# Transformer layer: a top-4 mixture-of-experts feed-forward, multi-head causal attention, then the feed-forward again

A Trainium2 kernel in raw Bass, and a series of changes to it. Each change is traced through the code, then its result is given.

`constants` builds identities and a mask; `project` normalises the tokens in 8 chunks of 512, forms queries, keys and values on PE in three passes over high and low halves, and cuts queries and keys into three BF16 parts that `sp` stores to the DRAM tensor `parts`. `Rows` loads those parts back, four heads at a time, into `q_rows` and `k_rows`. `attention` runs 4 batches of 4 quads: PE makes scores, DVE takes maxima, ACT exponentiates, Pool masks and sums heads, and `o_ps` collects the weighted values. `ffn` runs 16 experts per chunk with weights staged in groups of two. Each phase is a block with one program for each engine it uses; counted semaphores order the engines and the DMAs, several of them started above zero to mark buffers that begin free.

## The inputs

The reference program's inputs, by name, type and shape:

~~~text
L0_attn_x: float32 [4, 1024, 256]
L0_attn_WQ: float32 [256, 256]
L0_attn_bQ: float32 [256]
L0_attn_WK: float32 [256, 256]
L0_attn_bK: float32 [256]
L0_attn_WV: float32 [256, 256]
L0_attn_bV: float32 [256]
L0_attn_WO: float32 [16, 256]
L0_attn_bO: float32 [256]
L0_ffn_gate_w: float32 [16, 256]
L0_ffn_w1: float32 [16, 256, 128]
L0_ffn_w3: float32 [16, 256, 128]
L0_ffn_w2: float32 [16, 128, 256]
~~~

## The kernel

This version passes the check below. Parts that the changes do not touch are left out, as marked.

~~~python
from contextlib import ExitStack
import concourse.bass as bass
from concourse import mybir
F32 = mybir.dt.float32
F32R = mybir.dt.float32r
BF16 = mybir.dt.bfloat16
ALU = mybir.AluOpType
ACT = mybir.ActivationFunctionType
AX = mybir.AxisListType
P = 128
B, S, D = 4, 1024, 256
TOKENS = B * S
TILES = TOKENS // P
KT = D // P
CHUNK_TILES = 4
CHUNK = CHUNK_TILES * P
CHUNKS = TOKENS // CHUNK
E, TOP_K, INTER = 16, 4, 128
EPAD = 32
WCOLS = 2 * KT * INTER + D
WGROUP = 2
H, DH = 16, 16
QUAD = 4
QUADS = H // QUAD
QT = S // P
HALF = 512
EPS = 1e-5
EULER = 2.718281828459045
NEG = -1.0e30
Q_PART = [0, 0, 1, 0, 2, 1]
K_PART = [0, 1, 0, 2, 0, 1]
SROWS = DH * len(Q_PART)
MROWS = 2
class Steps:
    def __init__(self, eng, sem):
        self.eng, self.sem, self.n, self.base = eng, sem, 0, 0
# ... lines 37 to 43 left out
class Norm:
    def __init__(self, nc, ctx, name):
        def sb(n, shape, dt):
            return ctx.enter_context(nc.sbuf_tensor(f"{name}_{n}", shape, dt))
        def sem(n):
            return ctx.enter_context(nc.semaphore(f"{name}_{n}"))
# ... lines 50 to 60 left out
        self.turned = ctx.enter_context(nc.psum_tensor(f"{name}_turned", [P, 2, HALF], F32))
# ... lines 62 to 68 left out
    def vector_stats(self, dve, steps, x_res, c, tiles):
# ... lines 70 to 76 left out
        steps.then(ins)
        dve.tensor_scalar(self.veps[:, :], self.mv[:, :, 1], EPS, None, ALU.add).then_inc(self.veps_ready, 1)
    def pool_start(self, pool):
        pool.memset(self.power[:, :], -0.5).then_inc(self.root_ready, 1)
        pool.wait_ge(self.root_ready, 1)
# ... lines 82 to 103 left out
    def scalar_start(self, act):
        act.sem_inc(self.xt_ready, 2)
    def scalar_copy(self, act, j, k):
        act.wait_ge(self.turned_ready, k * CHUNK_TILES + j + 1)
        act.activation(self.xt[:, :, j * P:(j + 1) * P],
                       self.turned[:, j % 2, 0:KT * P].rearrange("p (h t) -> p h t", h=KT),
                       ACT.Copy).then_inc(self.xt_ready, 1)
    def scalar_hi(self, act, k, par):
        act.wait_ge(self.xt_ready, (k + 1) * CHUNK_TILES + 2)
        act.activation(self.xt_hi[:, bass.ds(par, 1), :, :], self.xt[:, :, :].rearrange("p (a h) t -> p a h t", a=1),
                       ACT.Copy).then_inc(self.hi_ready, 1)
    def vector_lo(self, dve, k, par):
        dve.wait_ge(self.hi_ready, k + 1)
        dve.tensor_tensor(self.xt_lo[:, bass.ds(par, 1), :, :], self.xt[:, :, :].rearrange("p (a h) t -> p a h t", a=1),
                          self.xt_hi[:, bass.ds(par, 1), :, :].bitcast(F32), ALU.subtract).then_inc(self.lo_ready, 1)
def three_passes(pe, out, a_hi, a_lo, b_hi, b_lo, first, last):
    pe.matmul(out, a_hi, b_hi, start=first, stop=False)
    pe.matmul(out, a_lo, b_hi, start=False, stop=False)
    return pe.matmul(out, a_hi, b_lo, start=False, stop=last)
def ffn(nc, name, x_in, x_res, ident, gate_w, w1, w3, w2, out):
    with ExitStack() as ctx:
        def sb(n, shape, dt):
            return ctx.enter_context(nc.sbuf_tensor(f"{name}_{n}", shape, dt))
        def ps(n, shape):
            return ctx.enter_context(nc.psum_tensor(f"{name}_{n}", shape, F32))
        def sem(n):
            return ctx.enter_context(nc.semaphore(f"{name}_{n}"))
# ... lines 131 to 183 left out
        def _(sp):
            def load_weights(g):
                if g >= 2:
                    sp.wait_ge(w_lo_ready, g - 1)
                n = KT * INTER
                for i, w in enumerate((w1, w3)):
                    for e in range(WGROUP):
                        sp.dma_start(w_stage[:, g % 2, e, i * n:(i + 1) * n].rearrange("p (k i) -> p k i", k=KT),
                                     w[g * WGROUP + e].rearrange("(k p) i -> p k i", p=P)).then_inc(w_loaded[g % 2], 16)
                es = slice(g * WGROUP, (g + 1) * WGROUP)
                sp.dma_start(w_stage[:, g % 2, :, 2 * n:], w2[es].rearrange("e p d -> p e d")).then_inc(w_loaded[g % 2], 16)
            sp.dma_start(gate_rows[:, :], gate_w).then_inc(gate_loaded, 16)
            if x_in is not None:
                x_view = x_in.rearrange("b (c j p) d -> (b c) p j d", p=P, j=CHUNK_TILES)
                sp.dma_start(x_res[:, 0:CHUNK_TILES, :], x_view[0]).then_inc(x_loaded[0], 16)
            load_weights(0)
            load_weights(1)
            if x_in is not None:
                for c in range(1, CHUNKS):
                    sp.dma_start(x_res[:, c * CHUNK_TILES:(c + 1) * CHUNK_TILES, :], x_view[c]).then_inc(x_loaded[c], 16)
            for g in range(2, E // WGROUP):
                load_weights(g)
            if out is not None:
                out_view = out.rearrange("b (c j p) d -> (b c) p j d", p=P, j=CHUNK_TILES)
                for c in range(CHUNKS):
                    sp.wait_ge(o_free[0], E * (c + 1) + 1)
                    sp.wait_ge(o_free[1], E * (c + 1) + 1)
                    sp.dma_start(out_view[c], x_res[:, c * CHUNK_TILES:(c + 1) * CHUNK_TILES, :]).then_inc(stored, 16)
                sp.wait_ge(stored, 16 * CHUNKS)
        @block.gpsimd
        def _(pool):
            norm.pool_start(pool)
            pool.memset(euler[:, :], EULER).then_inc(expo_ready, 1)
            pool.wait_ge(expo_ready, 1)
            norm.pool_root(pool, 0)
            with pool.Fori(1, CHUNKS) as k:
                norm.pool_root(pool, k)
                pool.wait_ge(shift_ready, k + 1)
                pool.tensor_tensor(expo[:, :, :].rearrange("p j e -> p (j e)"), euler[:, :],
                                   shifted[:, :, :].rearrange("p j e -> p (j e)"), ALU.pow).then_inc(expo_ready, 1)
        @block.scalar
        def _(act):
            norm.scalar_start(act)
            act.sem_inc(g_free, 2)
            def prepare(k, par, e):
                if 3 <= e < 3 + CHUNK_TILES:
                    norm.scalar_copy(act, e - 3, k)
                if e == 7:
                    norm.scalar_hi(act, k, par)
                if e == 9:
                    act.wait_ge(logit_turned, k + 1)
                    act.activation(logit_t[:, :], norm.turned[:, 0, 0:P], ACT.Copy).then_inc(logit_copied, 1)
            def expert(n, par):
                act.wait_ge(g_ready, n + 1)
                act.wait_ge(u_free, n + 1)
                act.activation(silu[:, par, :], g_ps[:, par, :], ACT.Silu).then_inc(g_free, 1)
                act.wait_ge(u_free, n + 3)
                act.wait_ge(o_ready[1], n + 1)
                act.activation(act_hi[:, par, :], act_f[:, par, :], ACT.Copy).then_inc(act_hi_ready, 1)
            def cut_weights(g):
                act.wait_ge(w_loaded[g % 2], 16 * w_dmas * (g // 2 + 1))
                act.activation(w_hi[:, g * WGROUP:(g + 1) * WGROUP, :], w_stage[:, g % 2, :, :],
                               ACT.Copy).then_inc(w_hi_ready, 1)
            cut_weights(0)
            for e in range(E):
                prepare(0, 0, e)
            act.wait_ge(shift_ready, 1)
            act.activation(expo[:, :, :], shifted[:, :, :], ACT.Exp).then_inc(first_expo_ready, 1)
            cut_weights(1)
            def chunk(c, prep, first=False):
                for e in range(E):
                    expert(c * E + e, e % 2)
                    if first and e % WGROUP == 0 and e // WGROUP + 2 < E // WGROUP:
                        cut_weights(e // WGROUP + 2)
                    if prep:
                        prepare(c + 1, (c + 1) % 2, e)
            chunk(0, True, True)
            with act.Fori(1, CHUNKS - 1) as c:
                chunk(c, True)
            chunk(CHUNKS - 1, False)
        @block.vector
        def _(dve):
# ... lines 266 to 317 left out
            def add_half(n, c, par, e, half):
                dve.wait_ge(o_ready[half], n + 3)
                dve.wait_ge(o_free[half], n + 1)
                for j in (2 * half, 2 * half + 1):
                    xs = x_res[:, bass.ds(c * CHUNK_TILES + j, 1), :]
                    ins = dve.scalar_tensor_tensor(
                        xs, o_ps[:, half, (j % 2) * D:(j % 2 + 1) * D].rearrange("p (a d) -> p a d", a=1),
                        score[:, bass.ds(par, 1), j, e:e + 1].rearrange("p a b -> p (a b)"),
                        xs, ALU.mult, ALU.add)
                ins.then_inc(o_free[half], 1)
            def expert(n, par, before):
                dve.wait_ge(g_free, n + 3)
                dve.wait_ge(u_ready, n + 1)
                dve.tensor_tensor(act_f[:, par, :], u_ps[:, par, :], silu[:, par, :], ALU.mult).then_inc(u_free, 1)
                if before is not None:
                    add_half(*before, 0)
                dve.wait_ge(act_hi_ready, n + 1)
                dve.wait_ge(o_ready[1], n + 1)
                dve.tensor_tensor(act_lo[:, par, :], act_f[:, par, :], act_hi[:, par, :].bitcast(F32),
                                  ALU.subtract).then_inc(act_lo_ready, 1)
                if before is not None:
                    add_half(*before, 1)
            def cut_weights(g):
                dve.wait_ge(w_hi_ready, g + 1)
                gs = slice(g * WGROUP, (g + 1) * WGROUP)
                dve.tensor_tensor(w_lo[:, gs, :], w_stage[:, g % 2, :, :], w_hi[:, gs, :].bitcast(F32),
                                  ALU.subtract).then_inc(w_lo_ready, 1)
            if x_in is not None:
                dve.wait_ge(x_loaded[0], 16)
            for e in range(E - 1):
                if e == 2:
                    dve.wait_ge(gate_turned, 1)
                    dve.tensor_copy(gate_t[:, :, 0:E],
                                    norm.turned[:, 0, 0:KT * E].rearrange("p (h e) -> p h e", h=KT)).then_inc(gate_ready, 1)
                if e == 8:
                    cut_weights(0)
                prepare(0, 0, e)
            dve.wait_ge(first_expo_ready, 1)
            weigh_experts(0)
            cut_weights(1)
            def chunk(c, first, prep):
                at = steps.n
                for e in range(E):
                    n = c * E + e
                    if e:
                        before = (n - 1, c, c % 2, e - 1)
                    else:
                        before = None if first else (n - 1, c - 1, (c + 1) % 2, E - 1)
                    expert(n, e % 2, before)
                    if first and e % WGROUP == 0 and e // WGROUP + 2 < E // WGROUP:
                        cut_weights(e // WGROUP + 2)
                    if first and e == 0 and x_in is not None:
                        for i in range(1, CHUNKS):
                            dve.wait_ge(x_loaded[i], 16)
                    if prep:
                        prepare(c + 1, (c + 1) % 2, e)
# ... lines 374 to 385 left out
        def _(pe):
# ... lines 387 to 389 left out
            for h in range(KT):
                ins = pe.transpose(norm.turned[:, 0, h * E:(h + 1) * E], gate_rows[:, h * P:(h + 1) * P], ident[0:E, 0:E])
            ins.then_inc(gate_turned, 1)
            pe.wait_ge(gate_ready, 1)
            def prepare(k, e):
                if 3 <= e < 3 + CHUNK_TILES:
# ... lines 396 to 403 left out
                if e == 10:
                    pe.wait_ge(logit_copied, k + 1)
                    pe.transpose(norm.turned[:, 1, 0:P], logit_t[:, :], ident[:, :]).then_inc(logit_ready, 1)
            def up(n, par, xpar, e, c):
                pe.wait_ge(w_hi_ready, e // WGROUP + 1)
                pe.wait_ge(w_lo_ready, e // WGROUP + 1)
                pe.wait_ge(norm.hi_ready, c + 1)
# ... lines 411 to 432 left out
            def chunk(c, first, prep):
                for e in range(E):
                    n = c * E + e
                    up(n, e % 2, c % 2, e, c)
                    if e or not first:
                        down(n - 1, (e + 1) % 2, (e + E - 1) % E)
                    if prep:
                        prepare(c + 1, e)
            chunk(0, True, True)
            with pe.Fori(1, CHUNKS - 1) as c:
                chunk(c, False, True)
            chunk(CHUNKS - 1, False, False)
            down(CHUNKS * E - 1, (E - 1) % 2, E - 1)
class Rows:
    def __init__(self, nc, ctx, parts):
        self.nc, self.parts = nc, parts
        self.q = [ctx.enter_context(nc.sbuf_tensor(f"q_rows{q}", [P, QUAD, S], BF16)) for q in range(QUADS)]
        self.k = [ctx.enter_context(nc.sbuf_tensor(f"k_rows{q}", [P, QUAD, S], BF16)) for q in range(QUADS)]
        self.loaded = [ctx.enter_context(nc.semaphore(f"qk_loaded{q}")) for q in range(QUADS)]
        self.load_dmas = len(K_PART) + len(Q_PART)
        self.load_incs = 16 * self.load_dmas
    def load(self, sp, b, q, which):
        for g in which:
            rows, i, order = (self.k, 1, K_PART) if g < len(K_PART) else (self.q, 0, Q_PART)
            g %= len(K_PART)
            src = self.parts[i, order[g], q * QUAD * DH:(q + 1) * QUAD * DH, bass.ds(b * S, S)]
            sp.dma_start(rows[q][g * DH:(g + 1) * DH, :, :],
                         src.rearrange("(h d) t -> d h t", d=DH)).then_inc(self.loaded[q], 16)
def project(nc, x_res, v_res, ident, weights, biases, parts, rows):
    with ExitStack() as ctx:
        def sb(n, shape, dt):
            return ctx.enter_context(nc.sbuf_tensor(f"proj_{n}", shape, dt))
        def sem(n):
            return ctx.enter_context(nc.semaphore(f"proj_{n}"))
        norm = Norm(nc, ctx, "proj_norm")
        w_stage = sb("w_stage", [P, 3, KT, D], F32)
        w_hi = sb("w_hi", [P, 3, KT, D], F32R)
        w_lo = sb("w_lo", [P, 3, KT, D], F32R)
        bias_cols = sb("bias_cols", [P, 2, KT], F32)
        bias_v = sb("bias_v", [P, 2, D], F32)
        whole = sb("whole", [P, 4, CHUNK], F32)
        rest = sb("rest", [P, 4, CHUNK], F32)
        cut = sb("cut", [P, 4, 3, CHUNK], BF16)
        qk_ps = ctx.enter_context(nc.psum_tensor("proj_qk_ps", [P, 4, HALF], F32))
        v_ps = ctx.enter_context(nc.psum_tensor("proj_v_ps", [P, 2, HALF], F32))
# ... lines 478 to 486 left out
        third_ready = sem("third_ready")
        stored = [sem(f"stored{i}") for i in range(4)]
        v_ready = sem("v_ready")
        v_free = sem("v_free")
        loads = 3 + 2 + 2
        block = ctx.enter_context(nc.Block())
        @block.sync
        def _(sp):
            for i, w in enumerate(weights):
                sp.dma_start(w_stage[:, i, :, :], w.rearrange("(k p) n -> p k n", p=P)).then_inc(loaded, 16)
            with nc.allow_non_contiguous_dma(reason="two columns of biases"):
                for i in range(2):
                    sp.dma_start(bias_cols[:, i, :], biases[i].rearrange("(k p) -> p k", p=P)).then_inc(loaded, 16)
            for i in range(2):
                sp.dma_start(bias_v[:, i, :], biases[2].rearrange("(a d) -> a d", a=1).broadcast_to([P, D])).then_inc(loaded, 16)
            def store(c, load=None):
                for i in range(4):
                    if load is not None and i:
                        rows.load(sp, 0, load, range(4 * i - 4, 4 * i))
                    sp.wait_ge(third_ready, c * 4 + i + 5)
                    sp.dma_start(parts[i // 2, :, (i % 2) * P:(i % 2 + 1) * P, bass.ds(c * CHUNK, CHUNK)]
                                 .rearrange("r p t -> p r t"), cut[:, i, :, :]).then_inc(stored[i], 16)
            first = S // CHUNK
            for c in range(first):
                store(c)
            for i in range(4):
                sp.wait_ge(stored[i], 16 * (first + 1))
            for c in range(first, first + QUADS):
                store(c, c - first)
            with sp.Fori(first + QUADS, CHUNKS) as c:
                store(c)
            for done in stored:
                sp.wait_ge(done, 16 * (CHUNKS + 1))
        @block.scalar
        def _(act):
            norm.scalar_start(act)
            for done in stored:
                act.sem_inc(done, 16)
            act.sem_inc(first_ready, 4)
            def second(c, i):
                act.wait_ge(rest_ready, c * 4 + i + 5)
                act.activation(cut[:, i, 1, :], rest[:, i, :], ACT.Copy).then_inc(second_ready, 1)
            def take(c, par, more):
                for i in range(4):
                    n = c * 4 + i
                    act.wait_ge(qk_ready, n + 1)
                    act.wait_ge(rest_ready, n + 1)
                    act.activation(whole[:, i, :], qk_ps[:, i, :], ACT.Identity,
                                   bias=bias_cols[:, i // 2, i % 2:i % 2 + 1]).then_inc(whole_ready, 1)
                    act.wait_ge(stored[i], 16 * (c + 1))
                    act.activation(cut[:, i, 0, :], qk_ps[:, i, :], ACT.Identity,
                                   bias=bias_cols[:, i // 2, i % 2:i % 2 + 1]).then_inc(first_ready, 1)
                    if more and i < 2:
                        norm.scalar_copy(act, 2 * i, c + 1)
                        norm.scalar_copy(act, 2 * i + 1, c + 1)
                    if more and i == 1:
                        norm.scalar_hi(act, c + 1, par)
                    if i:
                        second(c, i - 1)
                second(c, 3)
            act.wait_ge(loaded, 16 * loads)
            act.activation(w_hi[:, :, :, :], w_stage[:, :, :, :], ACT.Copy).then_inc(w_hi_ready, 1)
            for j in range(CHUNK_TILES):
                norm.scalar_copy(act, j, 0)
            norm.scalar_hi(act, 0, 0)
            with act.Fori(0, CHUNKS - 1) as c:
                take(c, (c + 1) % 2, True)
            take(CHUNKS - 1, None, False)
        @block.gpsimd
        def _(pool):
            norm.pool_start(pool)
            norm.pool_root(pool, 0)
            norm.pool_root(pool, 1)
            pool.sem_inc(rest_ready, 4)
            def take(c, norms):
                for i in range(4):
                    if norms and i == 2:
                        norm.pool_root(pool, c + 2)
                    n = c * 4 + i
                    pool.wait_ge(whole_ready, n + 1)
                    pool.wait_ge(first_ready, n + 5)
                    pool.wait_ge(third_ready, n + 1)
                    pool.tensor_tensor(rest[:, i, :], whole[:, i, :], cut[:, i, 0, :],
                                       ALU.subtract).then_inc(rest_ready, 1)
            with pool.Fori(0, CHUNKS - 2) as c:
                take(c, True)
            for c in (CHUNKS - 2, CHUNKS - 1):
                take(c, False)
        @block.vector
        def _(dve):
            steps = Steps(dve, steps_sem)
            dve.sem_inc(v_free, 2)
            dve.memset(v_res[:, :, :, DH:DH + 1], 1.0)
            def stats(k):
                norm.vector_stats(dve, steps, x_res, k, range(CHUNK_TILES))
            def apply(k):
                norm.vector_rstd(dve, steps, k)
                norm.vector_apply(dve, x_res, k, range(CHUNK_TILES))
            def third(c, i):
                dve.wait_ge(second_ready, c * 4 + i + 1)
                dve.tensor_tensor(cut[:, i, 2, :], rest[:, i, :], cut[:, i, 1, :],
                                  ALU.subtract).then_inc(third_ready, 1)
            def take_values(c, v):
                dve.wait_ge(v_ready, c * 2 + v + 1)
                dve.tensor_tensor(v_res[:, bass.ds(c * CHUNK_TILES + 2 * v, 2), :, 0:DH],
                                  v_ps[:, v, :].rearrange("p (j h d) -> p j h d", j=2, h=H),
                                  bias_v[:, :, :].rearrange("p j (h d) -> p j h d", h=H),
                                  ALU.add).then_inc(v_free, 1)
            dve.sem_inc(third_ready, 4)
            stats(0)
            apply(0)
            per = steps.n
            dve.wait_ge(w_hi_ready, 1)
            dve.tensor_tensor(w_lo[:, :, :, :].rearrange("p i k n -> p (i k n)"),
                              w_stage[:, :, :, :].rearrange("p i k n -> p (i k n)"),
                              w_hi[:, :, :, :].bitcast(F32).rearrange("p i k n -> p (i k n)"),
                              ALU.subtract).then_inc(w_lo_ready, 1)
            norm.vector_lo(dve, 0, 0)
            stats(1)
            apply(1)
            def chunk(c, par, split, norms):
                if norms:
                    stats(c + 2)
                third(c, 0)
                if split:
                    norm.vector_lo(dve, c + 1, par)
                third(c, 1)
                if norms:
                    apply(c + 2)
                take_values(c, 0)
                third(c, 2)
                take_values(c, 1)
                third(c, 3)
            with dve.Fori(0, CHUNKS - 2) as c:
                steps.base = c * per
                chunk(c, (c + 1) % 2, True, True)
                assert steps.n == 3 * per
            chunk(CHUNKS - 2, (CHUNKS - 1) % 2, True, False)
            chunk(CHUNKS - 1, None, False, False)
        @block.tensor
        def _(pe):
            def project_chunk(c, more):
                pe.wait_ge(norm.hi_ready, c + 1)
                pe.wait_ge(norm.lo_ready, c + 1)
                xt = [[t[:, bass.ds(c % 2, 1), h, :].rearrange("p a t -> p (a t)") for t in (norm.xt_hi, norm.xt_lo)]
                      for h in range(KT)]
                for i in range(4):
                    pe.wait_ge(first_ready, c * 4 + i + 1)
                    for h in range(KT):
                        ws = slice((i % 2) * P, (i % 2 + 1) * P)
                        ins = three_passes(pe, qk_ps[:, i, :], w_hi[:, i // 2, h, ws], w_lo[:, i // 2, h, ws],
                                           xt[h][0], xt[h][1], h == 0, h == KT - 1)
                    ins.then_inc(qk_ready, 1)
                    if more and i < 2:
                        norm.tensor_turn(pe, ident, 2 * i, c + 1)
                        norm.tensor_turn(pe, ident, 2 * i + 1, c + 1)
            def values(c, par):
                for v in range(2):
                    pe.wait_ge(v_free, c * 2 + v + 1)
                    for j in (2 * v, 2 * v + 1):
                        ts = slice(j * P, (j + 1) * P)
                        for h in range(KT):
                            ins = three_passes(pe, v_ps[:, v, (j % 2) * D:(j % 2 + 1) * D],
                                               norm.xt_hi[:, par, h, ts], norm.xt_lo[:, par, h, ts],
                                               w_hi[:, 2, h, :], w_lo[:, 2, h, :], h == 0, h == KT - 1)
                    ins.then_inc(v_ready, 1)
            for j in range(CHUNK_TILES):
                norm.tensor_turn(pe, ident, j, 0)
            pe.wait_ge(w_hi_ready, 1)
            pe.wait_ge(w_lo_ready, 1)
            with pe.Fori(0, CHUNKS // 2 - 1) as pair:
                for par in range(2):
                    project_chunk(pair * 2 + par, True)
                    values(pair * 2 + par, par)
            for c in (CHUNKS - 2, CHUNKS - 1):
                project_chunk(c, c < CHUNKS - 1)
                values(c, c % 2)
def attention(nc, x_res, v_res, ident, ident_b, mask_qk, wo, bo, rows):
    with ExitStack() as ctx:
        def sb(n, shape, dt):
            return ctx.enter_context(nc.sbuf_tensor(f"attn_{n}", shape, dt))
        def ps(n, shape):
            return ctx.enter_context(nc.psum_tensor(f"attn_{n}", shape, F32))
        def sem(n):
            return ctx.enter_context(nc.semaphore(f"attn_{n}"))
        q_rows, k_rows, qk_loaded = rows.q, rows.k, rows.loaded
        v_now = sb("v_now", [P, QUADS, QT, QUAD * (DH + 1)], F32)
        PROB = [0, 1, 2, 0, 1, 2, 3, 4]
# ... lines 675 to 727 left out
        AHEAD = 16
# ... lines 729 to 732 left out
        QUARTER = HALF // 2
# ... lines 734 to 736 left out
        WEIGH = [(6, 7, 8, 9), (10, 11, 12, 13), (14, 15, 16), (17, 18, 19), (20, 21), (22, 23), (24,), (25,)]
        LEAD = 12
        COPY_AT, TURN_AT, INVERT_AT, OUTPUT_AT = 3, 6, 7, 10
# ... lines 740 to 750 left out
            def take(self):
                bank, number = (self.odd + self.n) % 2, self.base + self.n
                self.n += 1
                return bank, number
            def sequence(self, b):
                self.base, self.n, self.odd = a_first + b * a_seq, 0, a_first % 2
        def b_place(b, q, n, first=False):
            at = q * b_unit + n - 1 + (n > TURN_AT) + (first and n <= TURN_AT)
            return at % 2, b * QUADS * b_unit + at
        def b_place_values(b, q, more):
            at = (q + 1) * b_unit + (TURN_AT if more else -1)
            return at % 2, b * QUADS * b_unit + at
        @block.sync
        def _(sp):
            def load_max(u, q):
                sp.wait_ge(max_cut, u + 1)
                for r in range(MROWS):
                    sp.dma_start(q_rows[q][SROWS + r:SROWS + r + 1, :, :].rearrange("p h (t c) -> p (h t) c", c=P),
                                 max_parts[:, r, :]).then_inc(max_loaded, 16)
            sp.wait_ge(wo_zeroed, 1)
            sp.wait_ge(o_zeroed, 1)
            for j in range(QT // 2):
                sp.dma_start(wo_block[32 * j:32 * j + DH, j, :], wo).then_inc(wo_loaded, 16)
                sp.dma_start(wo_block[32 * j + DH:32 * j + DH + 1, j, :], bo.rearrange("(a d) -> a d", a=1)).then_inc(wo_loaded, 16)
            load_max(0, 0)
            def sequence(b, last):
                for q in range(QUADS):
                    if not last or q < QUADS - 1:
                        load_max(b * QUADS + q + 1, (q + 1) % QUADS)
                    if not last:
                        sp.wait_ge(b_ready, b_place(b, q, steps_n - 1)[1] + 1)
                        rows.load(sp, b + 1, q, range(rows.load_dmas))
            with sp.Fori(0, B - 1) as b:
                sequence(b, False)
            sequence(B - 1, True)
        @block.gpsimd
        def _(pool):
            steps = Steps(pool, pool_steps_sem)
            pool.sem_inc(z_turned, 1)
            pool.sem_inc(values_taken, 1)
            pool.memset(wo_block[:, :, :], 0.0).then_inc(wo_zeroed, 1)
            pool.wait_ge(wo_zeroed, 1)
            for q in range(QUADS):
                ins = pool.memset(k_rows[q][SROWS:SROWS + MROWS, :, :], 1.0)
            ins.then_inc(ones_ready, 1)
            pool.wait_ge(ones_ready, 1)
            def copy(b, q):
                pool.tensor_copy(v_now[:, q, :, :],
                                 v_res[:, bass.ds(b * QT, QT), q * QUAD:(q + 1) * QUAD, :]
                                 .rearrange("p t h d -> p t (h d)")).then_inc(v_copied, 1)
            def head_sum(b, q):
                pool.wait_ge(inv_ready, b * QUADS + q + 1)
                ins = pool.tensor_tensor(weighted[:, :, :, :], values[:, :, :, 0:DH],
                                         inv[:, :, :, :].broadcast_to([P, QT, QUAD, DH]), ALU.mult)
                ins.then_inc(values_taken, 1)
                pool.wait_ge(values_taken, b * QUADS + q + 2)
# ... lines 807 to 817 left out
            def clear_masked(b, q, kt, first=False):
# ... lines 819 to 822 left out
                pool.affine_select(out=blocks, in_=blocks, compare_op=ALU.is_ge, fill=0.0, base=0,
                                   pattern=[[0, QUAD], [1, P]], channel_multiplier=-1).then_inc(masked, 1)
            for q in range(QUADS):
                copy(0, q)
            steps.then(pool.memset(z[:, :, :], 0.0))
            steps.then(pool.memset(z[:, :, DH:DH + 1], float(H)))
            def sequence(b, last):
                for q in range(QUADS):
                    more = not last or q < QUADS - 1
                    for kt in range(lead_kts, QT):
                        clear_masked(b, q, kt)
                    if more:
                        clear_masked(b, q + 1, 0)
                    if not last:
                        pool.wait_ge(pv_ready, (b * QUADS + q + 1) * QT + QT)
                        copy(b + 1, q)
                    head_sum(b, q)
                    if more:
                        for kt in range(1, lead_kts):
                            clear_masked(b, q + 1, kt)
            for kt in range(lead_kts):
                clear_masked(0, 0, kt, True)
            at = steps.n
            per = 2 + 3 * (QUADS - 2) + 2
            with pool.Fori(0, B - 1) as b:
                steps.base = b * per
                sequence(b, False)
                assert steps.n - at == per, (steps.n - at, per)
            steps.base = (B - 2) * per
            sequence(B - 1, True)
        @block.scalar
        def _(act):
            act.sem_inc(b_free, 2)
            act.sem_inc(o_copied, 1)
            act.wait_ge(wo_zeroed, 1)
            act.activation(o_ps[:, :], wo_block[:, :, :].rearrange("p j d -> p (j d)"), ACT.Copy).then_inc(o_zeroed, 1)
            def exponentials(b, q, n, first=False):
                kt, h, heads = slots[n]
                b, q = b + q // QUADS, q % QUADS
                slot, number = b_place(b, q, n, first)
                act.wait_ge(b_ready, number + 1)
                if h == 0:
                    before = max((k for k in range(kt) if PROB[k] == PROB[kt]), default=None)
                    if before is None:
                        before = max(k for k in range(QT) if PROB[k] == PROB[kt]) - QT
                    act.wait_ge(pv_ready, (b * QUADS + q) * QT + before + 1 + QT)
                at = kt * P if heads == 1 else 0
                act.activation(prob[PROB[kt]][:, h:h + heads, prob_at(kt, kt * P):prob_at(kt, S)],
                               b_ps[:, slot, :].rearrange("p (h t) -> p h t", h=heads)[:, :, at:at + S - kt * P],
                               ACT.Exp, scale=float(DH) ** -0.5).then_inc(b_free, 1)
            def finish(b, q, n, more):
                u = b * QUADS + q
                if n == COPY_AT:
                    act.wait_ge(pv_ready, (u + 1) * QT + QT)
                    act.activation(o_sb[:, :], o_ps[:, :], ACT.Copy).then_inc(o_copied, 1)
                if n == TURN_AT:
                    slot, number = b_place_values(b, q, more)
                    act.wait_ge(b_ready, number + 1)
                    act.wait_ge(values_taken, u + 1)
                    act.activation(values[:, :, :, :],
                                   b_ps[:, slot, :].rearrange("p (t h r) -> p t h r", t=QT, h=QUAD)[:, :, :, 0:DH + 1],
                                   ACT.Copy).then_inc(b_free, 1)
            def sequence(b, last):
                for q in range(QUADS):
                    more = not last or q < QUADS - 1
                    for n in range(LEAD, steps_n):
                        exponentials(b, q, n)
                    for n in range(LEAD):
                        if more:
                            exponentials(b, q + 1, n)
                        finish(b, q, n, more)
            for n in range(LEAD):
                exponentials(0, 0, n, True)
            with act.Fori(0, B - 1) as b:
                sequence(b, False)
            sequence(B - 1, True)
        @block.vector
        def _(dve):
            steps = Steps(dve, steps_sem)
            ring = Ring()
            dve.sem_inc(a_free, 2)
            def query_maxima(item, q):
                qt, first, keys, _, h, heads = item
                bank, number = ring.take()
                dve.wait_ge(a_ready, number + 1)
                dst = max_b[:, q % 2, h:h + heads, qt - QT // 2] if first else max_a[:, q % 2, h:h + heads, qt]
                dve.tensor_reduce(dst, a_ps[:, bank, 0:heads * keys].rearrange("p (h k) -> p h k", h=heads),
                                  AX.X, ALU.max).then_inc(a_free, 1)
            def join_maxima(q):
                dve.wait_ge(a_free, ring.base + ring.n + 2)
                dve.tensor_tensor(max_a[:, q % 2, :, QT // 2:], max_a[:, q % 2, :, QT // 2:], max_b[:, q % 2, :, :],
                                  ALU.max).then_inc(max_ready, 1)
            def cut_maxima():
                bank, number = ring.take()
                dve.wait_ge(a_ready, number + 1)
                ins = dve.tensor_scalar(neg_max[:, :], a_ps[0:QUAD * QT, bank, 0:P], -1.0, None, ALU.mult)
                ins.then_inc(a_free, 1)
                dve.wait_ge(a_free, number + 3)
                steps.then(dve.tensor_copy(max_parts[:, 0, :], neg_max[:, :]))
                dve.tensor_tensor(max_parts[:, 1, :], neg_max[:, :], max_parts[:, 0, :], ALU.subtract).then_inc(max_cut, 1)
            def invert(b, q, more):
                dve.wait_ge(b_free, b_place_values(b, q, more)[1] + 3)
                dve.wait_ge(values_taken, b * QUADS + q + 1)
                dve.reciprocal(inv[:, :, :, :], values[:, :, :, DH:DH + 1]).then_inc(inv_ready, 1)
            def take_z():
                for i in range(2):
# ... lines 929 to 984 left out
        def _(pe):
            ring = Ring()
            pe.sem_inc(pv_ready, QT)
            def query_major(item, q):
# ... lines 989 to 992 left out
                for i in range(heads):
                    end = (i + 1) * keys
                    ins = pe.matmul(a_ps[:, bank, i * keys:end], q_rows[q][0:SROWS, h0 + i, qt * P:(qt + 1) * P],
                                    k_rows[q][0:SROWS, h0 + i, first:first + keys], start=True, stop=not diagonal)
                    if diagonal:
                        ins = pe.matmul(a_ps[:, bank, end - P:end], ident_b[:, :], mask_qk[:, :],
                                        start=False, stop=True)
                ins.then_inc(a_ready, 1)
            def key_major(b, q, n, part, first=False):
                kt, h0, heads = slots[n]
                slot, number = b_place(b, q, n, first)
                if part == 0:
                    pe.wait_ge(b_free, number + 1)
                depth = SROWS + MROWS
                if heads == 1:
                    at = max(part * HALF, kt * P)
                    products = [(h0, at, (part + 1) * HALF, at)]
                else:
                    products = [(h0 + i, kt * P, S, i * S // heads) for i in range(part * heads // 2, (part + 1) * heads // 2)]
                for h, begin, end, at in products:
                    ins = pe.matmul(b_ps[:, slot, at:at + end - begin], k_rows[q][0:depth, h, kt * P:(kt + 1) * P],
                                    q_rows[q][0:depth, h, begin:end], start=True, stop=True)
                if part == 1:
                    ins.then_inc(b_ready, 1)
            def weigh(b, q, n, first=False):
                u = b * QUADS + q
                for kt, places in enumerate(WEIGH):
                    if n not in places:
                        continue
                    quarter = quarters(kt)[places.index(n)]
                    at, end = max(quarter * QUARTER, kt * P), (quarter + 1) * QUARTER
                    if n == places[0]:
                        pe.wait_ge(b_free, b_place(b, q, last_slot[kt], first)[1] + 3)
# ... lines 1026 to 1028 left out
                    if n == places[-1]:
                        pe.wait_ge(masked, u * QT + kt + 1)
                    for h in range(QUAD):
                        ins = pe.matmul(o_ps[32 * h:32 * h + DH + 1, at:end],
                                        v_now[:, q, kt, h * (DH + 1):(h + 1) * (DH + 1)],
# ... lines 1034 to 1059 left out
            def output(b):
                pe.wait_ge(z_turned, b + 2)
                for i in range(QT // 2):
                    bank, number = ring.take()
                    pe.wait_ge(a_free, number + 1)
                    pe.matmul(a_ps[:, bank, :], z_t[:, i // 2, :],
                              wo_block[:, 2 * (i % 2):2 * (i % 2) + 2, :].rearrange("p j d -> p (j d)"),
                              start=True, stop=True).then_inc(a_ready, 1)
            def step(b, q, n, more, more2, first=False):
                u = b * QUADS + q
                if n == 0:
                    pe.wait_ge(max_loaded, 16 * MROWS * (u + 1))
                items, ahead = beside(n)
                if not (more if ahead == 1 else more2):
                    items = []
                elif n == AHEAD:
                    pe.wait_ge(qk_loaded[(q + 2) % QUADS], rows.load_incs * (b + 1 + (q + 2) // QUADS))
                for part in range(2):
                    for item in items[part:part + 1]:
# ... lines 1079 to 1084 left out
                weigh(b, q, n, first)
            pe.wait_ge(qk_loaded[0], rows.load_incs)
            for item in banks:
                query_major(item, 0)
            pe.wait_ge(qk_loaded[1], rows.load_incs)
            for i, item in enumerate(banks[:early]):
                query_major(item, 1)
                if i == 1:
                    turn_maxima(0, 0)
            pe.wait_ge(ones_ready, 1)
            pe.wait_ge(o_zeroed, 1)
            for n in range(LEAD):
                step(0, 0, n, True, True, True)
# ... lines 1098 to 1118 left out
def constants(nc, ident, ident_b, mask_qk):
    with ExitStack() as ctx:
        filled = ctx.enter_context(nc.semaphore("filled"))
        made = ctx.enter_context(nc.semaphore("made"))
        block = ctx.enter_context(nc.Block())
        @block.gpsimd
        def _(pool):
            for t in (ident, ident_b, mask_qk):
                ins = pool.memset(t[:, :], 0.0)
                ins.then_inc(filled, 1)
            pool.wait_ge(filled, 3)
            for t in (ident, ident_b):
                pool.affine_select(out=t[:, :], in_=t[:, :], compare_op=ALU.not_equal, fill=1.0, base=0,
                                   pattern=[[-1, P]], channel_multiplier=1).then_inc(made, 1)
            pool.affine_select(out=mask_qk[:, :], in_=mask_qk[:, :], compare_op=ALU.is_ge, fill=NEG, base=0,
                               pattern=[[-1, P]], channel_multiplier=1).then_inc(made, 1)
            pool.wait_ge(made, 3)
def program(nc, x, wq, bq, wk, bk, wv, bv, wo, bo, gate_w, w1, w3, w2, out):
    with ExitStack() as ctx:
        def sb(n, shape, dt):
            return ctx.enter_context(nc.sbuf_tensor(n, shape, dt))
# ... lines 1140 to 1145 left out
        parts = nc.dram_tensor("qk_parts", [2, 3, D, TOKENS], BF16, kind="Internal").ap()
        with nc.sbuf_tensor("v_res", [P, TILES, H, DH + 1], F32) as v_res:
# ... lines 1148 to 1152 left out
_INS = ["L0_attn_x", "L0_attn_WQ", "L0_attn_bQ", "L0_attn_WK", "L0_attn_bK", "L0_attn_WV", "L0_attn_bV",
        "L0_attn_WO", "L0_attn_bO", "L0_ffn_gate_w", "L0_ffn_w1", "L0_ffn_w3", "L0_ffn_w2"]
def kernel(**inputs):
# ... lines 1156 to 1161 left out
    for name in _INS:
        a = _np.ascontiguousarray(inputs[name])
        arrays[f"in_{name}_dram"] = a
        args.append(nc.dram_tensor(f"in_{name}_dram", a.shape, _mybir.dt.from_np(a.dtype), kind="ExternalInput").ap())
    args.append(nc.dram_tensor("out_0_dram", (B, S, D), F32, kind="ExternalOutput").ap())
# ... lines 1167 to 1170 left out
~~~

## The check

Each version is built for the chip and then run in the instruction-level simulator with its race detector on. The run must end, and the outputs must be finite and agree with the reference within bounds. A version can fail by a data race (a PSUM bank conflict among them), a semaphore race, a deadlock, NaN or inf, wrong values, a read of memory that it has not written, or a refusal by the build. The simulator fills memory that was never written with NaN and refuses most reads of bytes that still belong to an earlier tile.

## Change 1, to the kernel above

~~~diff
--- before.py
+++ after.py
@@ -788,8 +788,6 @@
             steps = Steps(pool, pool_steps_sem)
             pool.sem_inc(z_turned, 1)
             pool.sem_inc(values_taken, 1)
-            pool.memset(wo_block[:, :, :], 0.0).then_inc(wo_zeroed, 1)
-            pool.wait_ge(wo_zeroed, 1)
             for q in range(QUADS):
                 ins = pool.memset(k_rows[q][SROWS:SROWS + MROWS, :, :], 1.0)
             ins.then_inc(ones_ready, 1)
~~~

This change removes the Pool engine's memset of `wo_block`, with its increment of `wo_zeroed`, and the Pool wait that followed it. Two things are to be checked: whether the rows of `wo_block` that no DMA fills are written before the copy into `o_ps` and the matmuls in `output` read them, and whether `wo_zeroed` still reaches the 1 that `sp` and `act` wait for.

`sp` fills, for each of four `j`, rows `32 * j` to `32 * j + DH` of column block `j`: 17 rows. The printed writer of all other rows was the removed memset. ACT's copy reads `wo_block[:, :, :]` whole into `o_ps`, so it would read rows of `wo_block` that nothing has written. That fault is real but is never reached, because the copy stands behind `act.wait_ge(wo_zeroed, 1)`.

The removed memset carried the one printed increment of `wo_zeroed`, which now stays at 0 against waits for 1. `sp` stops at `sp.wait_ge(wo_zeroed, 1)`, so the eight DMAs and `load_max(0, 0)` are not issued and `max_loaded` stays at 0. ACT stops at its own wait, so `o_zeroed` stays at 0 and no `exponentials` run.

PE works through its early `query_major` items, passes `ones_ready`, and stops at `pe.wait_ge(o_zeroed, 1)`, ahead of the first `step`; no `key_major` product is made. Nothing queued behind these three waits raises `wo_zeroed`. DVE and Pool run out of inputs in turn, and the block deadlocks.

Verdict: it deadlocks.

Result: the version deadlocked.

~~~text
DeadlockException: Deadlock detected!
simulate(): machine quiescent with 18 timeline(s) still parked — deadlock:
  core 0 I-4837: parked on SemWait { wait: SyncWait { sync_type: semaphore, id: 170, ant_name: Some("attn_wo_zeroed"), wait_mode: sem_ge_imm, wait_value: Some(1), wait_reg: None }, receive_overhead_ns: 0 }
  core 0 I-5065: parked on SemWait { wait: SyncWait { sync_type: semaphore, id: 177, ant_name: Some("attn_b_free"), wait_mode: sem_ge_imm, wait_value: Some(6), wait_reg: None }, receive_overhead_ns: 8 }
  core 0 I-5492: parked on SemWait { wait: SyncWait { sync_type: semaphore, id: 170, ant_name: Some("attn_wo_zeroed"), wait_mode: sem_ge_imm, wait_value: Some(1), wait_reg: None }, receive_overhead_ns: 8 }
[cut]
~~~

## Change 2, to the kernel above

~~~diff
--- before.py
+++ after.py
@@ -515,8 +515,6 @@
                 store(c, c - first)
             with sp.Fori(first + QUADS, CHUNKS) as c:
                 store(c)
-            for done in stored:
-                sp.wait_ge(done, 16 * (CHUNKS + 1))
         @block.scalar
         def _(act):
             norm.scalar_start(act)
~~~

This change removes `sp`'s closing waits on the four `stored` semaphores in `project`. Two things are to be checked: whether the last stores have finished reading `cut` before its bytes are released and written again, and whether every store into `parts` has landed before a later `rows.load` in `attention` reads those columns.

`store` waits for `third_ready`, which says that `cut[:, i, :, :]` is filled; nothing in it waits for its own DMA. ACT's `act.wait_ge(stored[i], 16 * (c + 1))` guards the next overwrite: for chunk 7 it asks for 128, the starting 16 plus the stores of chunks 0 to 6. The four stores of chunk 7, which bring each semaphore to 144, were awaited only by the removed loop.

`sp` can therefore end its program with up to four DMAs in flight, each reading 128 partitions of 3 * 512 BF16 values from `cut`. Issue is not completion for a DMA. `project` returns, its `ExitStack` frees `cut`, and `attention` allocates its own tensors, `wo_block` among them, from space that includes the freed bytes. Pool's first memset there is of `wo_block`, with no wait before it. A store still in flight can then read `cut` from bytes that now belong to `wo_block` or another tensor of `attention`.

As for the second place, chunk 7 holds columns 3584 to 4095, and no wait for `stored` at 144 stands before the batch-3 `rows.load`. That load is issued only at `b` = 2, long after the conflict over `cut`, which is met at the entry to `attention`.

Verdict: it reads memory that it has not written, or goes out of bounds.

Result: the version read memory that it had not written, or went out of bounds.

~~~text
RuntimeError: Attempt to read data for sbuf tensor proj_cut (id: 70) accessed memory that's potentially conflicting with
  - attn_wo_block (line 665, 
~~~

## Change 3, to the kernel above

~~~diff
--- before.py
+++ after.py
@@ -520,8 +520,8 @@
         @block.scalar
         def _(act):
             norm.scalar_start(act)
-            for done in stored:
-                act.sem_inc(done, 16)
+            for s in stored:
+                act.sem_inc(s, 16)
             act.sem_inc(first_ready, 4)
             def second(c, i):
                 act.wait_ge(rest_ready, c * 4 + i + 5)
@@ -544,11 +544,11 @@
                     if i:
                         second(c, i - 1)
                 second(c, 3)
-            act.wait_ge(loaded, 16 * loads)
-            act.activation(w_hi[:, :, :, :], w_stage[:, :, :, :], ACT.Copy).then_inc(w_hi_ready, 1)
             for j in range(CHUNK_TILES):
                 norm.scalar_copy(act, j, 0)
             norm.scalar_hi(act, 0, 0)
+            act.wait_ge(loaded, 16 * loads)
+            act.activation(w_hi[:, :, :, :], w_stage[:, :, :, :], ACT.Copy).then_inc(w_hi_ready, 1)
             with act.Fori(0, CHUNKS - 1) as c:
                 take(c, (c + 1) % 2, True)
             take(CHUNKS - 1, None, False)
~~~

This change renames a loop variable and moves ACT's `loaded` wait and `w_hi` copy in `project` after chunk 0's `scalar_copy` and `scalar_hi` calls. Two things are to be checked: whether chunk 0's turns and copies can complete without any engine first needing `w_hi_ready`, and whether every read of `w_stage`, `bias_cols` and `bias_v` is still ordered after `loaded`.

For chunk 0, DVE runs `stats(0)` and `apply(0)` ahead of `dve.wait_ge(w_hi_ready, 1)`. Pool runs `norm.pool_root(pool, 0)` straight after `pool_start`. PE issues its four `norm.tensor_turn(pe, ident, j, 0)` calls ahead of its own `w_hi_ready` wait. ACT's four `scalar_copy` calls wait for `turned_ready` at 1 to 4, and `scalar_hi` waits for `xt_ready` at 4 + 2 = 6, which is the starting 2 plus the four copies. No engine in this chain stands behind `w_hi_ready`, so ACT reaches the moved lines. The copy then raises `w_hi_ready` and releases the waits of DVE and PE on it.

`loads` is 3 + 2 + 2 = 7 and `sp` issues seven DMAs that raise `loaded`, so `act.wait_ge(loaded, 16 * loads)` at 112 means all have landed. ACT reads `w_stage` right after this wait, and `bias_cols` only in `take`, later in its program. DVE reads `w_stage` for `w_lo`, and `bias_v` in `take_values`, both behind its `w_hi_ready` wait, whose increment comes after 112. The calls moved ahead touch `turned`, `xt` and `xt_hi`, none of which these DMAs fill.

Verdict: it passes the check.

Result: the version passed the check.
